# A change to a kernel

A Trainium2 kernel in raw Bass. Each change is traced through the code before it is run; then its result is given, and at the end why.

## The inputs

The reference program's inputs, by name, type and shape:

~~~text
x: float32 [32, 128, 256]
ctx_1024: float32 [32, 128, 256]
L0_xattn_igate_w: float32 [8, 768]
L0_xattn_igate_b: float32 [8]
L0_xattn_fgate_w: float32 [8, 768]
L0_xattn_fgate_b: float32 [8]
L0_xattn_out_w: float32 [256]
L0_ffn_gate_w: float32 [256, 8]
L0_ffn_w1: float32 [8, 256, 1024]
L0_ffn_b1: float32 [8, 1024]
L0_ffn_w2: float32 [8, 1024, 256]
L0_ffn_b2: float32 [8, 256]
~~~

## The kernel

This version passes the check below. Parts that the changes do not touch are left out, as marked.

~~~python
from contextlib import ExitStack
import concourse.bass as bass
from concourse import mybir
ALU = mybir.AluOpType
ACT = mybir.ActivationFunctionType
AX = mybir.AxisListType.X
F32 = mybir.dt.float32
F16 = mybir.dt.float16
BF16 = mybir.dt.bfloat16
I32 = mybir.dt.int32
P = 128
R = 2 * P
EPS = 1e-6
LN_EPS = 1e-5
BIG = 1e30
W_SCALE = 64.0
class Chain:
    def __init__(self, sem, per_step):
        self.sem, self.per_step, self.base, self.n = sem, per_step, 0, 0
    def begin(self, step):
        self.base, self.n = step * self.per_step, 0
    def inc(self, ins):
        self.n += 1
        ins.then_inc(self.sem, 1)
    def wait(self, eng):
        eng.wait_ge(self.sem, self.base + self.n)
    def link(self, eng, ins):
        self.inc(ins)
        self.wait(eng)
    def end(self):
        assert self.n == self.per_step, (self.n, self.per_step)
def build(nc, x, ctx_in, igate_w, igate_b, fgate_w, fgate_b, out_w, gate_w, w1, b1, w2, b2, out):
    NB, S, D = x.shape
    NH = igate_b.shape[0]
    DH = D // NH
    HG = P // DH
    KC = D // P
    NE, _, F = w1.shape
    FC = F // P
    SB = 4
    NSTEP = NB // SB
    T = NB * S
    G = SB * NH
# ... lines 44 to 55 stand in the diff
    ctx_dram = ctx_in.rearrange("(g j) s d -> g s j d", j=SB)
    out_dram = out.rearrange("(g j) s d -> g s j d", j=SB)
    out_rows = out.rearrange("b s d -> (b s) d")
    xf_dram = nc.dram_tensor("xf_rows", (T, D), F32, kind="Internal").ap()
    xf_step = xf_dram.rearrange("(g j s) d -> g s j d", j=SB, s=S)
    scan_dram = nc.dram_tensor("scan_rows", (NSTEP, G, P), F32, kind="Internal").ap()
    table = nc.dram_tensor("expert_table", (TABLE, 2), I32, kind="Internal").ap()
    w1_dram = w1.rearrange("e (k p) f -> (e k) p f", p=P)
    w2_dram = w2.rearrange("e (h c p) d -> (e h) p c d", h=2, p=P)
    NPIECE = NE * 4
    PW = 1024
    assert NPIECE == NB and F == PW and FC * D == 2 * PW
    with ExitStack() as ctx:
# ... lines 69 to 72 left out
        w1s = sb("w1_halves", [P, NE, 2, KC, F], F16)
        w2s = sb("w2_halves", [P, NE, 2, FC, D], F16)
# ... lines 75 to 77 left out
        ctxb = sb("ctx_slots", [P, SB, D])
        normed = sb("normed", [P, SB, D])
        vaug = sb("v_centred_and_one", [P, 2, SB, NH, DH + 1])
        qkT = sb("q_and_k_halves", [P, 2, SB, 2, 2 * KC, P], F16)
        E = sb("decay_slots", [P, SB, NH, P])
        Hs = sb("h_slots", [P, SB, NH, DH + 1])
# ... lines 84 to 93 left out
        wgr = E[:, 2, 0, 0:6 * KC * NH].rearrange("p (c o) -> p c o", c=3 * KC)
        graw = E[:, 3, 0, 0:2 * NH].rearrange("p (a h) -> p a h", a=2)
        b1raw = E[0:NE * FC, 1, 0, :]
        gwr = E[:, 3, 1, 0:KC * NE].rearrange("p (k e) -> p k e", k=KC)
        wg = sb("gate_w_halves", [P, 2, 2 * KC, 2 * NH], F16)
        gw = sb("router_w_halves", [P, 2, KC, NE], F16)
        b1T = sb("b1_turned", [P, NE, FC])
        revidx = sb("rev_index", [P, SB, NE])
        ebase = sb("expert_base", [P, NE])
        tok = sb("token_ids", [P, SB])
        h_flat = sb("routing_work", [P, 5 * SB * NE])
        dl, key, oh1, oh2, dl2 = (
            h_flat[:, n * SB * NE:(n + 1) * SB * NE].rearrange("p (j e) -> p j e", j=SB) for n in range(5))
# ... lines 107 to 113 stand in the diff
        b2r = qkT[:, 0, :, :, :, :].rearrange("p j w c t -> p (j w c t)").bitcast(F32).rearrange(
            "p (e d) -> p e d", e=NE)
        st = sb("bn_parts", [P, SB, 6])
        mv = sb("mean_var", [P, SB, 2])
        ve = sb("var_eps", [P, SB])
        lnv = sb("ln_var", [P, SB])
        rs = sb("rstd", [P, SB])
        nt1 = sb("newton", [P, SB])
        nb = sb("minus_mean_rstd", [P, SB])
# ... lines 123 to 140 left out
        kmax = sb("key_max", [P, SB])
        m2 = sb("top2", [P, SB])
        mask = sb("chosen", [P, SB, NE], BF16)
        p2 = sb("exp_top2", [P, SB])
        den = sb("gate_sum", [P, SB])
        slotf = sb("slot_f", [P, SB, 2])
        sloti = sb("slot_i", [P, SB, 2], I32)
        rec = sb("record", [P, SB, 2, 2], I32)
# ... lines 149 to 158 stand in the diff
        ps_x = ctx.enter_context(nc.psum_tensor("route_bank", [P, 512], F32))
        ps_t = ctx.enter_context(nc.psum_tensor("pv_odd", [P, 512], F32))
        ps_pv = (ps_h, ps_t)
        ps_gate = ps_m[:, 0:G * 2].rearrange("p (j a h) -> p j a h", j=SB, a=2)
        ps_cs = ps_m[:, 64:64 + G]
        ps_aT = ps_m[0:G, 128:128 + P]
        ps_ab = ps_m[:, 256:256 + G]
        ps_log = ps_x[:, 0:SB * NE].rearrange("p (j e) -> p j e", j=SB)
        ps_rank = ps_x[:, 64:64 + SB * NE]
        ps_tot = ps_x[:, 128:128 + NE]
# ... lines 169 to 171 left out
        s_tl = sem("tiles_listed")
        s_ij = sem("tile_numbers")
        c_tl = Chain(sem("tile_list_steps"), 0)
# ... lines 175 to 257 left out
        with nc.Block() as block:
            @block.sync
            def _(sp):
                sp.dma_start(xin[:, :, :], xs_dram[0]).then_inc(s_x, 16)
                sp.dma_start(ctxb[:, :, :], ctx_dram[0]).then_inc(s_ctx, 16)
# ... lines 263 to 268 left out
                sp.sem_inc(s_held, 1)
                sp.dma_start(table.rearrange("(p n) w -> p n w", p=P),
                             stage[:, 0, 0:2 * TB].bitcast(I32).rearrange("p (n w) -> p n w", w=2)).then_inc(s_tab, 16)
                sp.wait_ge(s_tab, 16)
                def weights(n_half, half):
                    src = (w1_dram, w2_dram)[half]
# ... lines 275 to 277 left out
                    sp.dma_start(dst, src[n_half]).then_inc(s_w[half], 16)
                def write_scan(step):
                    g = number(step)
                    sp.wait_ge(s_run, g + 1)
                    sp.sem_inc(s_held, 1)
                    sp.dma_start(scan_dram[g], arun[:, :]).then_inc(s_scan, 16)
                def read_scan(step, free, places):
                    g = number(step)
                    sp.wait_ge(s_scan, (g + 1) * 16)
                    sp.sem_inc(s_held, 1)
                    for j in places:
                        if free:
                            sp.wait_ge(s_pv, g * SB + (j + 1 - SB))
                        sp.sem_inc(s_held, 1)
                        sp.dma_start(E[:, j, :, :],
                                     scan_dram[g, j * NH:j * NH + NH, :].partition_broadcast(P)).then_inc(s_e[j], 16)
                def load_x(step):
                    g = number(step)
                    sp.wait_ge(s_qn, g * SB)
                    sp.sem_inc(s_held, 1)
                    sp.dma_start(xin[:, :, :], xs_dram[g]).then_inc(s_x, 16)
                def load_ctx(step, first):
                    g = number(step)
                    sp.wait_ge(s_tq, g * SB)
                    sp.sem_inc(s_held, 1)
                    sp.wait_ge(s_vc, g)
                    sp.sem_inc(s_held, 1)
                    if not first:
                        sp.wait_ge(s_lg, g - 1)
                    sp.sem_inc(s_held, 1)
                    sp.dma_start(ctxb[:, :, :], ctx_dram[g]).then_inc(s_ctx, 16)
                def write_xf(step):
                    g = number(step)
                    sp.wait_ge(s_xf, (g + 1) * SB)
                    sp.sem_inc(s_held, 1)
                    sp.dma_start(xf_step[g], normed[:, :, :]).then_inc(s_xfo, 16)
                def write_x1(step):
                    g = number(step)
                    sp.wait_ge(s_x1, g + 1)
                    sp.sem_inc(s_held, 1)
# ... lines 318 to 326 left out
                def body(last, step, nxt, after_next):
                    g = number(step)
                    if last is not None:
                        write_xf(last)
                        sp.wait_ge(s_xo, g * 16)
                        sp.sem_inc(s_held, 1)
# ... lines 333 to 336 left out
                    if last is not None:
                        sp.wait_ge(s_lo, g * SB)
                        sp.sem_inc(s_held, 1)
# ... lines 340 to 345 left out
                    sp.sem_inc(s_held, 1)
# ... lines 347 to 350 left out
                    sp.sem_inc(s_held, 1)
                    weights(g * 2 + 1, 1)
                    if nxt is not None:
                        read_scan(nxt, True, range(3, SB))
                        sp.wait_ge(s_lo, g * SB + 3)
                        sp.sem_inc(s_held, 1)
                        weights(g * 2 + 2, 0)
                    write_x1(step)
                    if after_next is not None and not (isinstance(g, int) and g + 3 == NSTEP):
# ... lines 360 to 366 left out
            def _(pool):
                pool.sem_inc(s_rf, 1)
                pool.sem_inc(s_xfo, 16)
                tab0 = stage[:, 0, 0:2 * TB].rearrange("p (n w) -> p n w", w=2)
                pool.iota(tab0[:, :, 0:1].bitcast(I32), [[0, TB]], base=T, channel_multiplier=0).then_inc(s_tab0, 1)
# ... lines 372 to 376 left out
                pool.affine_select(out=ident[:, :], in_=ident[:, :], compare_op=ALU.not_equal, fill=1.0,
                                   base=0, pattern=[[-1, P]], channel_multiplier=1).then_inc(s_cp, 1)
                pool.affine_select(out=tri[:, :], in_=tri[:, :], compare_op=ALU.is_ge, fill=0.0,
                                   base=0, pattern=[[1, P]], channel_multiplier=-1).then_inc(s_cp, 1)
                pool.affine_select(out=tri_s[:, :], in_=tri_s[:, :], compare_op=ALU.is_ge, fill=0.0,
                                   base=-1, pattern=[[1, P]], channel_multiplier=-1).then_inc(s_cp, 1)
# ... lines 383 to 386 left out
                pool.iota(it_rev[:, :, :], [[0, SB], [-1, NE]], base=NE, channel_multiplier=0).then_inc(s_cp, 1)
                pool.iota(it_base[:, :], [[T, NE]], base=0, channel_multiplier=0).then_inc(s_cp, 1)
                pool.iota(it_tok[:, :], [[S, SB]], base=0, channel_multiplier=1).then_inc(s_cp, 1)
                pool.wait_ge(s_tab, 16)
                big = pool.to_reg(BIG)
                def masks(step):
                    g = number(step)
                    for j in range(SB):
                        pool.wait_ge(s_e[j], (g + 1) * 16)
                        pool.sem_inc(s_held, 1)
                        pool.affine_select(out=E[:, j, :, :], in_=E[:, j, :, :], compare_op=ALU.is_ge, fill=big,
                                           base=0, pattern=[[0, NH], [1, P]], channel_multiplier=-1).then_inc(s_em, 1)
                def prologue(step, nxt):
                    masks(step)
                def x1_of(step):
                    g = number(step)
                    pool.wait_ge(s_ho, g + 1)
                    pool.sem_inc(s_held, 1)
                    pool.tensor_tensor(work[:, :, :], work[:, :, :],
                                       outw[:, :].unsqueeze(1).broadcast_to([P, SB, D]), ALU.mult).then_inc(s_hw, 1)
                    pool.wait_ge(s_hw, g + 1)
                    pool.wait_ge(s_xr, (g + 1) * 16)
                    pool.sem_inc(s_held, 1)
                    pool.tensor_tensor(xres[:, :, :], xres[:, :, :], work[:, :, :], ALU.add).then_inc(s_x1, 1)
                def scatter(step):
                    g = number(step)
                    pool.wait_ge(s_rec, g + 1)
                    pool.sem_inc(s_held, 1)
# ... lines 415 to 419 left out
                                oob_is_err=False).then_inc(s_sc, 16)
                    pool.wait_ge(s_sc, (g + 1) * (2 * SB * 16))
                    pool.sem_inc(s_rf, 1)
                def body(last, step, nxt, after_next):
                    if nxt is not None:
                        masks(nxt)
                        x1_of(step)
                    if last is not None:
# ... lines 428 to 434 stand in the diff
            def _(act):
                act.preload_act_table_set("natural_log_exp_and_others")
                for o, gate in ((0, igate_w), (NH, fgate_w)):
                    for r in range(HG):
                        act.dma_start(wraw[o + KC * r:o + KC * r + KC, :], gate[r::HG, :]).then_inc(s_const, 16)
                act.dma_start(b1raw, b1.rearrange("e (c p) -> (e c) p", p=P)).then_inc(s_const, 16)
                def rsqrt_guess(var, ln, y, chain, ready, done, count):
                    act.wait_ge(ready, count)
# ... lines 443 to 447 left out
                def normalize(src, done):
                    for j in range(SB):
                        act.activation(normed[:, j, :], src[:, j, :], ACT.Identity, scale=rs[:, j:j + 1],
# ... lines 451 to 465 left out
                def turned(step, j):
                    g = number(step)
                    act.wait_ge(s_tq, g * SB + j + 1)
                    act.activation(qkT[:, step[1], j, 0, :, :].rearrange("p c t -> p (c t)"), ps_s[:, j, :],
# ... lines 470 to 477 left out
                def exp_minus_max(step):
                    g = number(step)
                    act.wait_ge(s_mld, g + 1)
                    for j in range(SB):
                        ins = act.activation(
                            en[:, step[1], j, :].rearrange("p (u k) -> p k u", u=KC),
                            mld[:, j * NH:(j + 1) * NH].rearrange("p (k u) -> p k u", u=KC), ACT.Exp, scale=-1.0)
                    ins.then_inc(s_en, 1)
                def decay(step, j):
# ... lines 487 to 489 left out
                    for c in range(NH):
                        ins = act.activation(E[:, j, c, :], E[:, j, c, :], ACT.Exp, scale=-1.0,
                                             bias=acol[:, step[1], j * NH + c:j * NH + c + 1])
                    ins.then_inc(s_ee, 1)
                def weights_high(step, n):
# ... lines 495 to 498 left out
                    else:
                        dst = w2s[:, bass.ds(g, 1), 0, q * (FC // 2):(q + 1) * (FC // 2), :].rearrange(
                            "p a c d -> p (a c d)")
                    act.activation(dst, stage[:, half, :], ACT.Copy, scale=W_SCALE).then_inc(s_hi, 1)
                def h_out(step, j, first=False):
# ... lines 504 to 508 left out
                    act.activation(Hs[:, j, :, :], h, ACT.Copy)
# ... lines 510 to 594 left out
            def _(pe):
                pe.wait_ge(s_cp, 10)
                def turn(step, j, first):
# ... lines 598 to 601 left out
                    for c in range(KC):
                        pe.transpose(ps_s[:, j, c * P:(c + 1) * P], normed[:, j, c * P:(c + 1) * P], ident[:, :])
                    for c in range(KC):
                        ins = pe.transpose(ps_s[:, j, (KC + c) * P:(KC + c + 1) * P],
                                           ctxb[:, j, c * P:(c + 1) * P], ident[:, :])
                    ins.then_inc(s_tq, 1)
                def gates(step, first):
# ... lines 609 to 613 left out
                    for j in range(SB):
                        for c in range(2 * KC):
                            for n, (a, b) in enumerate(HALVES):
                                ins = pe.matmul(ps_m[:, j * 2 * NH:(j + 1) * 2 * NH], qkT[:, step[1], j, a, c, :],
                                                wg[:, b, c, :], start=(c == 0 and n == 0),
                                                stop=(c == 2 * KC - 1 and n == 2))
                    ins.then_inc(s_gt, 1)
# ... lines 621 to 629 left out
                def turn_max(step):
                    g = number(step)
                    pe.wait_ge(s_run, g + 1)
                    pe.sem_inc(s_held, 1)
                    pe.transpose(ps_ab, arun[:, :], ident[0:G, 0:G]).then_inc(s_ab, 1)
                def scores(step, j):
                    g = number(step)
                    pe.wait_ge(s_cm, g * SB + j + 1)
                    for u in range(KC):
                        for n, (a, b) in enumerate(HALVES):
                            for k in range(HG):
                                r = slice(DH * k, DH * k + DH)
                                ins = pe.matmul(ps_s[:, k, u * P:(u + 1) * P], qkT[r, step[1], j, a, KC + u, :],
                                                qkT[r, step[1], j, b, u, :], start=(n == 0), stop=(n == 2))
                    ins.then_inc(s_s, 1)
                def times_v(step, j):
# ... lines 646 to 648 left out
                    for u in range(KC):
                        for k in range(HG):
                            h = u * HG + k
                            ins = pe.matmul(ps_pv[j % 2][:, h * (DH + 1):(h + 1) * (DH + 1)], E[:, j, k * KC + u, :],
                                            vaug[:, step[1], j, h, :], start=True, stop=True)
                    ins.then_inc(s_pv, 1)
                def turn_xf(step, r):
# ... lines 656 to 658 left out
                    for j in range(2):
                        for c in range(KC):
                            ins = pe.transpose(ps_x[:, (j * KC + c) * P:(j * KC + c + 1) * P],
                                               normed[:, 2 * r + j, c * P:(c + 1) * P], ident[:, :])
                    ins.then_inc(s_xt, 1)
                def logits(step):
                    g = number(step)
                    pe.wait_ge(s_xl, g * (SB // 2) + SB // 2 + 1)
                    for j in range(SB):
                        for c in range(KC):
                            for n, (a, b) in enumerate(HALVES):
                                ins = pe.matmul(ps_log[:, j, :], xT[:, a, j, c, :], gw[:, b, c, :],
                                                start=(c == 0 and n == 0), stop=(c == KC - 1 and n == 2))
                    ins.then_inc(s_lg, 1)
                def ranks(step):
# ... lines 674 to 680 left out
                    for j in range(SB):
                        ins = pe.matmul(ps_tot, ones[:, :], mask[:, j, :], start=(j == 0), stop=(j == SB - 1))
                    ins.then_inc(s_rk, 1)
                def turn_weights():
                    pe.wait_ge(s_const, 16 * (2 * HG + 5))
                    for c in range(3 * KC):
                        ins = pe.transpose(ps_x[:, 16 * c:16 * c + 16], wraw[:, c * P:(c + 1) * P],
                                           ident[0:2 * NH, 0:2 * NH])
                    ins = pe.transpose(ps_x[:, 256:256 + NE * FC], b1raw, ident[0:NE * FC, 0:NE * FC])
                    ins.then_inc(s_wt, 1)
# ... lines 691 to 733 left out
                pe.sem_inc(s_lg, 1)
                run_steps(pe, prologue, body, epilogue)
            @block.vector
            def _(dve):
                for s, n in ((s_cm, 1), (s_hev, 2), (s_xl, 1)):
                    dve.sem_inc(s, n)
# ... lines 740 to 744 left out
                def stats(c, src, parts, mean_var, var_eps, ready):
# ... lines 746 to 748 left out
                    dve.sem_inc(s_held, 1)
# ... lines 750 to 752 left out
                    dve.tensor_scalar(var_eps[:, :], mean_var[:, :, 1], LN_EPS, None, ALU.add).then_inc(ready, 1)
# ... lines 754 to 757 left out
                def next_norm(step):
# ... lines 759 to 761 left out
                    dve.scalar_tensor_tensor(out=nb[:, :], in0=mv[:, :, 0], scalar=-1.0, in1=rs[:, :],
                                             op0=ALU.mult, op1=ALU.mult).then_inc(s_nb, 1)
                    c_dn.end()
                def centre_v(step):
# ... lines 766 to 768 left out
                    dve.tensor_reduce(vs, ctx_h, AX, ALU.add).then_inc(s_vs, 1)
                    dve.wait_ge(s_vs, number(step) + 1)
                    v = vaug[:, step[1], :, :, :].rearrange("p j h e -> p (j h) e")[:, :, 0:DH]
                    dve.scalar_tensor_tensor(out=v, in0=vs.unsqueeze(2).broadcast_to([P, G, DH]), scalar=-1.0 / DH,
                                             in1=ctx_h, op0=ALU.mult, op1=ALU.add).then_inc(s_vc, 1)
                def q_low(step, j):
                    dve.wait_ge(s_te, number(step) * SB + j + 1)
                    hi, lo = (qkT[:, step[1], j, a, :, :].rearrange("p c t -> p (c t)") for a in range(2))
                    dve.tensor_tensor(lo, ps_s[:, j, :], hi, ALU.subtract).then_inc(s_ql, 1)
                def gate_bias(step):
# ... lines 779 to 787 left out
                    dve.scalar_tensor_tensor(out=nabs[:, :, :], in0=f, scalar=-1.0, in1=f, op0=ALU.mult,
                                             op1=ALU.min).then_inc(s_na, 1)
                def log_f(step):
# ... lines 791 to 793 left out
                    dve.scalar_tensor_tensor(out=lsg[:, :, :], in0=f, scalar=0.0, in1=lsg[:, :, :], op0=ALU.min,
                                             op1=ALU.subtract).then_inc(s_ls, 1)
                def next_a(step):
                    g = number(step)
                    dve.wait_ge(s_cs, g + 1)
                    c_dg.inc(dve.tensor_copy(csb[:, :], ps_cs))
                    dve.tensor_tensor(acol[:, step[1], :].rearrange("p (j h) -> p j h", j=SB), gs[:, :, 0, :],
                                      ps_cs.rearrange("p (j h) -> p j h", j=SB), ALU.subtract).then_inc(s_a, 1)
                def running_max(step, first):
# ... lines 803 to 807 left out
                    dve.tensor_tensor_scan(arun[:, :], ps_aT, low[:, :].broadcast_to([G, P]), -3e38, ALU.max, ALU.max).then_inc(s_run, 1)
                def max_log_decay(step):
# ... lines 810 to 812 left out
                    dve.tensor_tensor(mld[:, :], csb[:, :], ps_ab, ALU.add).then_inc(s_mld, 1)
                    c_dg.end()
                def weights_low(step, n):
# ... lines 816 to 818 left out
                    if half == 0:
                        hi, lo = (w1s[:, bass.ds(e, 1), a, k, :].rearrange("p a f -> p (a f)") for a in range(2))
                    else:
                        hi, lo = (w2s[:, bass.ds(e, 1), a, k * (FC // 2):(k + 1) * (FC // 2), :].rearrange("p a c d -> p (a c d)")
                                  for a in range(2))
                    dve.scalar_tensor_tensor(out=lo, in0=stage[:, half, :], scalar=W_SCALE, in1=hi, op0=ALU.mult,
                                             op1=ALU.subtract).then_inc(s_lo, 1)
                def c_of(step, j):
# ... lines 827 to 829 left out
                    c = E[:, j, :, :].rearrange("p (k u) s -> p k (u s)", u=KC)
                    dve.scalar_tensor_tensor(out=c, in0=ps_s[:, :, 0:KC * P], scalar=QK_SCALE, in1=c,
                                             op0=ALU.mult, op1=ALU.mult).then_inc(s_cm, 1)
                def h_norm(step):
# ... lines 834 to 838 left out
                    c.inc(dve.tensor_reduce(ssq[:, :], sq, AX, ALU.add))
                    rows = Hs[:, :, :, DH]
                    c.link(dve, dve.scalar_tensor_tensor(out=nrm[:, :, :], in0=rows, scalar=-1.0, in1=rows,
                                                         op0=ALU.mult, op1=ALU.max))
                    c.link(dve, dve.tensor_tensor(nrm[:, :, :], nrm[:, :, :], en[:, step[1], :, :], ALU.max))
                    n = nrm[:, :, :].rearrange("p j h -> p (j h)")
                    c.link(dve, dve.tensor_scalar(n, n, EPS, None, ALU.add))
                    c.link(dve, dve.reciprocal(rn[:, :], n))
                    c.link(dve, dve.tensor_tensor(hv[:, :], ssq[:, :], rn[:, :], ALU.mult))
                    c.link(dve, dve.scalar_tensor_tensor(out=hv[:, :], in0=hv[:, :], scalar=1.0 / DH, in1=rn[:, :],
                                                         op0=ALU.mult, op1=ALU.mult))
                    dve.tensor_scalar(hv[:, :], hv[:, :], LN_EPS, None, ALU.add).then_inc(s_hve, 1)
                def h_scaled(step, last):
# ... lines 852 to 855 left out
                    c.link(dve, dve.tensor_tensor(hy[:, :], hy[:, :], rn[:, :], ALU.mult))
                    h = Hs[:, :, :, :].rearrange("p j h e -> p (j h) e")[:, :, 0:DH]
                    dve.tensor_tensor(sq, h, hy[:, :].unsqueeze(2).broadcast_to([P, G, DH]), ALU.mult).then_inc(s_ho, 1)
                    if last:
                        dve.wait_ge(s_ho, g + 1)
                        dve.tensor_tensor(work[:, :, :], work[:, :, :],
                                          outw[:, :].unsqueeze(1).broadcast_to([P, SB, D]), ALU.mult).then_inc(s_hw, 1)
                        dve.wait_ge(s_hw, g + 1)
                        dve.wait_ge(s_xr, (g + 1) * 16)
                        dve.tensor_tensor(xres[:, :, :], xres[:, :, :], work[:, :, :], ALU.add).then_inc(s_x1, 1)
# ... lines 866 to 871 left out
                def x1_norm(step):
                    g, c = number(step), c_dl
                    dve.wait_ge(s_rs2, g + 1)
                    dve.scalar_tensor_tensor(out=nb[:, :], in0=mv[:, :, 0], scalar=-1.0, in1=rs[:, :],
                                             op0=ALU.mult, op1=ALU.mult).then_inc(s_xb, 1)
                def wide(ap):
                    return ap.unsqueeze(2).broadcast_to([P, SB, NE])
                def xf_low(step, r):
                    dve.wait_ge(s_xe, number(step) * (SB // 2) + r + 1)
                    hi, lo = (xT[:, a, 2 * r:2 * r + 2, :, :].rearrange("p j c t -> p (j c t)") for a in range(2))
                    dve.tensor_tensor(lo, ps_x[:, :], hi, ALU.subtract).then_inc(s_xl, 1)
                def choose(step):
                    g, c = number(step), c_dl
                    dve.wait_ge(s_lg, g + 2)
                    c.link(dve, dve.tensor_reduce(m1[:, :], ps_log, AX, ALU.max))
                    c.link(dve, dve.tensor_tensor(dl[:, :, :], ps_log, wide(m1[:, :]), ALU.subtract))
                    c.link(dve, dve.scalar_tensor_tensor(out=key[:, :, :], in0=dl[:, :, :], scalar=0.0,
                                                         in1=revidx[:, :, :], op0=ALU.is_equal, op1=ALU.mult))
                    c.link(dve, dve.tensor_reduce(kmax[:, :], key[:, :, :], AX, ALU.max))
                    c.link(dve, dve.tensor_tensor(oh1[:, :, :], key[:, :, :], wide(kmax[:, :]), ALU.is_equal))
                    c.link(dve, dve.scalar_tensor_tensor(out=dl2[:, :, :], in0=oh1[:, :, :], scalar=-BIG,
                                                         in1=dl[:, :, :], op0=ALU.mult, op1=ALU.add))
                    dve.tensor_reduce(m2[:, :], dl2[:, :, :], AX, ALU.max).then_inc(s_m2, 1)
                    dve.wait_ge(s_m2, g + 1)
                    c.link(dve, dve.tensor_tensor(key[:, :, :], dl2[:, :, :], wide(m2[:, :]), ALU.is_equal))
                    c.link(dve, dve.tensor_tensor(key[:, :, :], key[:, :, :], revidx[:, :, :], ALU.mult))
                    c.link(dve, dve.tensor_reduce(kmax[:, :], key[:, :, :], AX, ALU.max))
                    c.link(dve, dve.tensor_tensor(oh2[:, :, :], key[:, :, :], wide(kmax[:, :]), ALU.is_equal))
                    dve.tensor_tensor(mask[:, :, :], oh1[:, :, :], oh2[:, :, :], ALU.add).then_inc(s_mk, 1)
                def records(step):
# ... lines 902 to 905 left out
                    c.link(dve, dve.tensor_scalar(den[:, :], p2[:, :], 1.0, None, ALU.add))
                    c.link(dve, dve.reciprocal(den[:, :], den[:, :]))
                    c.inc(dve.tensor_copy(recf[:, :, 0, 1], den[:, :]))
                    c.inc(dve.tensor_tensor(recf[:, :, 1, 1], den[:, :], p2[:, :], ALU.mult))
                    for k in range(2):
                        c.inc(dve.tensor_copy(rec[:, :, k, 0], tok[:, :]))
                    c.wait(dve)
                    dve.wait_ge(s_rk, g + 1)
                    c.inc(dve.tensor_scalar(tok[:, :], tok[:, :], float(SB * S), None, ALU.add))
                    c.link(dve, dve.tensor_tensor(rsum[:, :, :], ps_rank.rearrange("p (j e) -> p j e", j=SB),
                                                  fill[:, :].unsqueeze(1).broadcast_to([P, SB, NE]), ALU.add))
                    c.inc(dve.tensor_tensor(fill[:, :], fill[:, :], ps_tot, ALU.add))
                    for oh, t in ((oh1, tmp1), (oh2, tmp2)):
                        c.inc(dve.tensor_tensor(t[:, :, :], oh[:, :, :], rsum[:, :, :], ALU.mult))
                    c.wait(dve)
                    for k, t in enumerate((tmp1, tmp2)):
                        c.inc(dve.tensor_reduce(slotf[:, :, k], t[:, :, :], AX, ALU.add))
# ... lines 923 to 928 left out
                def constants():
                    dve.wait_ge(s_wt, 1)
                    c_cd = Chain(sem("dve_setup"), 0)
                    c_cd.inc(dve.tensor_copy(wgr[:, :, :], ps_x[:, 0:16 * 3 * KC].rearrange("p (c o) -> p c o", c=3 * KC)))
                    for a in range(2):
                        c_cd.inc(dve.tensor_copy(gbias[:, a, :].rearrange("p (k u) -> p k u", u=KC),
                                                 graw[:, a, :].rearrange("p (u k) -> p k u", u=KC)))
                    c_cd.inc(dve.tensor_copy(b1T[:, :, :], ps_x[:, 256:256 + NE * FC].rearrange("p (e c) -> p e c", e=NE)))
                    c_cd.inc(dve.tensor_copy(revidx[:, :, :], it_rev[:, :, :]))
                    c_cd.inc(dve.tensor_copy(ebase[:, :], it_base[:, :]))
                    c_cd.inc(dve.tensor_copy(fill[:, :], it_base[:, :]))
                    c_cd.inc(dve.tensor_copy(tok[:, :], it_tok[:, :]))
                    c_cd.wait(dve)
                    c_cd.link(dve, dve.tensor_tensor(wgr[:, KC:2 * KC, :], wgr[:, KC:2 * KC, :],
                                                     wgr[:, 2 * KC:3 * KC, :], ALU.add))
                    c_cd.link(dve, dve.tensor_scalar(wg[:, 0, :, :], wgr[:, 0:2 * KC, :], W_SCALE, None, ALU.mult))
                    c_cd.link(dve, dve.scalar_tensor_tensor(out=wg[:, 1, :, :], in0=wgr[:, 0:2 * KC, :], scalar=W_SCALE,
                                                            in1=wg[:, 0, :, :], op0=ALU.mult, op1=ALU.subtract))
                    c_cd.link(dve, dve.tensor_scalar(gw[:, 0, :, :], gwr, W_SCALE, None, ALU.mult))
                    c_cd.link(dve, dve.scalar_tensor_tensor(out=gw[:, 1, :, :], in0=gwr, scalar=W_SCALE,
                                                            in1=gw[:, 0, :, :], op0=ALU.mult, op1=ALU.subtract))
                    dve.sem_inc(s_cd, 1)
# ... lines 951 to 1000 left out
                    if last is not None:
                        records(last)
                def epilogue(step):
                    weights_low(step, 3)
                    x1_stats(step)
                    x1_norm(step)
                    xf_low(step, 0)
                    xf_low(step, 1)
# ... lines 1009 to 1037 stand in the diff
        hh = [x.rearrange("p (w c t) -> p w c t", w=2, c=FC) for x in (
            E[:, 2:4, :, :].rearrange("p a c t -> p (a c t)").bitcast(F16),
            qkT[:, 1, :, :, :, :].rearrange("p j w c t -> p (j w c t)"))]
        xh = normed[:, :, :].rearrange("p (a b) d -> p a (b d)", a=2).bitcast(F16).rearrange(
            "p a (w c t) -> p a w c t", w=2, c=KC)
        yo = [x[:, 2 * b:2 * b + 2, :] for x in (ctxb, work) for b in range(2)]
        ps_xt = ps_t
        ps_y = (ps_h, ps_m)
        FQ = FC // 4
        s_ig = [sem(f"gather_ids_in{k}") for k in range(4)]
        s_is = [sem(f"scatter_ids_in{k}") for k in range(4)]
        s_gx = [sem(f"rows_in{k}") for k in range(4)]
# ... lines 1050 to 1054 left out
        s_hhi = sem("gelu_high")
        s_hh = sem("gelu_halves")
        s_l2 = sem("layer2")
        s_yb = sem("rows_with_bias")
        s_y = sem("rows_gated")
        s_add = sem("rows_added")
        s_af = sem("scatter_ids_free")
        L20, Y0, FREE0 = 1, 4, 3
        class Turn:
# ... lines 1064 to 1069 stand in the diff
                return (self.i + ((self.u + ahead) // 4 + 1)) * (16 * dmas)
        def run_turns(eng, turn):
            turn(Turn(0, 0), True, NT)
            with eng.Fori(0, LOOP_TURNS) as i:
                for u in range(1, 5):
                    turn(Turn(i, u), False, NT)
            for t in range(4 * LOOP_TURNS + 1, NT + 1):
                turn(Turn(0, t), False, NT - t)
        with nc.Block() as block:
            @block.sync
            def _(sp):
                sp.wait_ge(s_tl, 2)
                def ids(tr, ahead, dst, sems, wait=None):
                    row = sp.value_load(rowi[0:1, bass.ds(tr.t + ahead, 1)], min_val=0, max_val=PAD_ROW)
                    if wait is not None:
                        wait()
                    sp.dma_start(dst[:, tr.slot(ahead), :, :],
                                 table[bass.ds(row, R), :].rearrange("(b p) w -> p b w", p=P))\
                      .then_inc(sems[tr.slot(ahead)], 16)
                def turn(tr, first, left):
                    if first:
                        for k in range(4):
                            ids(tr, k, ids_g, s_ig)
                        ids(tr, 0, ids_s, s_is)
                    if left > 4:
                        ids(tr, 4, ids_g, s_ig, lambda: sp.wait_ge(s_gx[tr.slot(0)], tr.landed(0, 2)))
                    if left > 1:
# ... lines 1097 to 1104 stand in the diff
                def gather(tr, ahead):
                    k = tr.slot(ahead)
                    pool.wait_ge(s_ig[k], tr.landed(ahead))
                    pool.sem_inc(s_held, 1)
                    for b in range(R // P):
                        pool.indirect_dma_start(xg[:, k, b, :], None, xf_dram,
                                                bass.IndirectOffsetOnAxis(ap=ids_g[:, k, b, 0:1], axis=0),
                                                bounds_check=T - 1, oob_is_err=False).then_inc(s_gx[k], 16)
                def add_rows(tr):
                    k = tr.slot(-1)
                    for b in range(R // P):
                        pool.wait_ge(s_y, tr.t * 2 + (Y0 - 1 + b))
                        pool.sem_inc(s_held, 1)
                        pool.indirect_dma_start(out_rows, bass.IndirectOffsetOnAxis(ap=ids_s[:, k, b, 0:1], axis=0),
                                                yo[k][:, b, :], None, bounds_check=T - 1, oob_is_err=False,
                                                compute_op=ALU.add).then_inc(s_add, 16)
                    pool.wait_ge(s_add, tr.t * (16 * 2))
                    pool.sem_inc(s_af, 1)
                def turn(tr, first, left):
                    if first:
                        for ahead in range(3):
                            gather(tr, ahead)
                    if left > 3:
                        if not first:
                            pool.wait_ge(s_xT, tr.t)
                        gather(tr, 3)
# ... lines 1131 to 1143 stand in the diff
                def layer1(tr, expert, first):
# ... lines 1145 to 1157 stand in the diff
                            ins.then_inc(s_l1, 1)
                def layer2(tr, expert):
                    k = tr.slot(-1)
                    for f in range(FC):
                        if f % FQ == 0:
# ... lines 1163 to 1173 stand in the diff
                def turn(tr, first, left):
                    if first:
                        turn_rows(tr, 0)
                    else:
                        last = pe.value_load(exi[0:1, bass.ds(tr.t - 1, 1)], min_val=0, max_val=NE - 1)
                    if left > 0:
                        expert = pe.value_load(exi[0:1, bass.ds(tr.t, 1)], min_val=0, max_val=NE - 1)
                        pe.wait_ge(s_xh, tr.t + 1)
                        if left > 1:
                            turn_rows(tr, 1)
                        layer1(tr, expert, first)
                    if not first:
                        pe.wait_ge(s_y, tr.t * 2 + (Y0 - 4))
# ... lines 1187 to 1189 left out
            def _(act):
                act.preload_act_table_set("gelu_and_others")
                act.wait_ge(s_tl, 2)
                def turn(tr, first, left):
                    if not left > 0:
                        return
                    expert = act.value_load(exi[0:1, bass.ds(tr.t, 1)], min_val=0, max_val=NE - 1)
                    for q in range(4):
                        if not first:
                            act.wait_ge(s_hh, tr.t * 4 + (q - 3))
# ... lines 1200 to 1206 stand in the diff
            @block.vector
            def _(dve):
                dve.sem_inc(s_y, Y0)
                dve.wait_ge(s_tl, 2)
# ... lines 1211 to 1225 stand in the diff
                def gate_rows(tr, expert):
# ... lines 1227 to 1241 stand in the diff
                    else:
                        expert = dve.value_load(exi[0:1, bass.ds(tr.t - 1, 1)], min_val=0, max_val=NE - 1)
                    if left > 1:
                        if not first:
                            dve.wait_ge(s_l1, tr.t * 4)
                        split_rows(tr, 1)
                    if left > 0:
                        if not first:
# ... lines 1250 to 1272 left out
~~~

## The check

Each version is built for the chip and then run in the instruction-level simulator with its race detector on. The run must end, and the outputs must be finite and agree with the reference within bounds. A version can fail by a data race, a semaphore race, a deadlock, NaN or inf, wrong values, a read of memory that it has not written, or a refusal by the build. The simulator fills memory that was never written with NaN and refuses most reads of bytes that still belong to an earlier tile.

## Change 1, to the kernel above

~~~diff
--- before.py
+++ after.py
@@ -44,12 +44,12 @@
     QK_SCALE = float(DH) ** -0.5
     assert S == P and D == KC * P and NH == KC * HG and NSTEP % 2 == 0
     NT = (2 * T + NE * (R - 1)) // R
-    NL = NT + 2
+    NBIG = max((2 * T - k * (P + 1)) // R + k for k in range(NE + 1))
+    NV = 2 * NE
     PAD_ROW = NE * T
     TABLE = NE * T + R
     TB = TABLE // P
-    LOOP_TURNS = (NT - 3) // 4
-    assert 4 * LOOP_TURNS + 3 == NT
+    LOOP_TURNS = (NBIG - 3) // 4
     HALVES = ((0, 0), (0, 1), (1, 0))
     DVE_NEXT, DVE_GATES, DVE_HERE, DVE_LAST, ACT_NEXT, ACT_HERE, ACT_LAST = 11, 2, 11, 31, 1, 1, 1
     xs_dram = x.rearrange("(g j) s d -> g s j d", j=SB)
@@ -107,7 +107,7 @@
         rsum, tmp1, tmp2 = dl, key, dl2
         it_rev, it_base, it_tok = dl.bitcast(I32), key[:, 0, :].bitcast(I32), oh1[:, 0, 0:SB].bitcast(I32)
         v_flat = vaug[0:1, :, :, :, :].rearrange("p a j h e -> p (a j h e)")
-        exf, pastf, rowf, jf, it_j, rowi, exi = (v_flat[:, n * NL:(n + 1) * NL] for n in range(7))
+        exf, pastf, rowf, jf, it_j, rowi, exi, lastf = (v_flat[:, n * NT:(n + 1) * NT] for n in range(8))
         it_j, rowi, exi = (a.bitcast(I32) for a in (it_j, rowi, exi))
         xT = ctxb[:, :, :].rearrange("p j d -> p (j d)").bitcast(F16).rearrange(
             "p (w j c t) -> p w j c t", w=2, j=SB, c=KC)
@@ -149,10 +149,11 @@
         fill = sb("expert_fill", [P, NE])
         ids_g = sb("ids_for_gather", [P, 4, R // P, 2], I32)
         ids_s = sb("ids_for_scatter", [P, 4, R // P, 2], I32)
-        cntf, cnti, ntf, zer, endf = (v_flat[:, 7 * NL + n * NE:7 * NL + (n + 1) * NE] for n in range(5))
-        cnti = cnti.bitcast(I32)
-        cmpf = Hs[0:1, :, :, :].rearrange("p j h e -> p (j h e)")[:, 0:NL * NE].rearrange(
-            "p (t e) -> p t e", e=NE)
+        ntf, zer, endf, basef, deltaf, cntf, totf, cnti, toti = (
+            v_flat[:, 8 * NT + n * (NV + 1):8 * NT + (n + 1) * (NV + 1)] for n in range(9))
+        cnti, toti = cnti.bitcast(I32), toti.bitcast(I32)
+        cmpf = Hs[0:1, :, :, :].rearrange("p j h e -> p (j h e)")[:, 0:NT * NV].rearrange(
+            "p (t v) -> p t v", v=NV)
         ps_s = ctx.enter_context(nc.psum_tensor("scores", [P, HG, 512], F32))
         ps_h = ctx.enter_context(nc.psum_tensor("pv", [P, 512], F32))
         ps_m = ctx.enter_context(nc.psum_tensor("gate_bank", [P, 512], F32))
@@ -428,7 +429,7 @@
                         scatter(last)
                 def epilogue(step):
                     pool.wait_ge(s_pv, NSTEP * SB)
-                    pool.iota(it_j, [[1, NL]], base=0, channel_multiplier=0).then_inc(s_ij, 1)
+                    pool.iota(it_j, [[1, NT]], base=0, channel_multiplier=0).then_inc(s_ij, 1)
                     scatter(step)
                 run_steps(pool, prologue, body, epilogue)
             @block.scalar
@@ -1009,29 +1010,42 @@
                     choose(step)
                     records(step)
                 run_steps(dve, prologue, body, epilogue)
-                one, c, NJ = slice(0, 1), c_tl, NL
+                one, c = slice(0, 1), c_tl
+                big, small = slice(0, NE), slice(NE, NV)
                 dve.wait_ge(s_ij, 1)
                 c.inc(dve.tensor_copy(jf, it_j))
-                c.inc(dve.memset(zer[:, :], 0.0))
-                c.link(dve, dve.tensor_tensor(cntf[:, :], fill[one, :], ebase[one, :], ALU.subtract))
-                c.link(dve, dve.tensor_scalar(cnti[:, :], cntf[:, :], float(R - 1), None, ALU.add))
-                c.link(dve, dve.tensor_scalar(cnti[:, :], cnti[:, :], R.bit_length() - 1, None,
+                c.inc(dve.memset(zer, 0.0))
+                c.link(dve, dve.tensor_tensor(cntf[:, big], fill[one, :], ebase[one, :], ALU.subtract))
+                c.link(dve, dve.tensor_scalar(cnti[:, big], cntf[:, big], float(P - 1), None, ALU.add))
+                c.inc(dve.tensor_scalar(toti[:, big], cnti[:, big], P.bit_length() - 1, None,
+                                        ALU.logical_shift_right))
+                c.link(dve, dve.tensor_scalar(toti[:, small], cnti[:, big], R.bit_length() - 1, None,
                                               ALU.logical_shift_right))
-                c.link(dve, dve.tensor_copy(ntf[:, :], cnti[:, :]))
-                c.link(dve, dve.tensor_tensor_scan(endf[:, :], ntf[:, :], zer[:, :], 0.0, ALU.add, ALU.add))
-                jw = jf[:, :].unsqueeze(2).broadcast_to([1, NJ, NE])
-                ew = endf[:, :].unsqueeze(1).broadcast_to([1, NJ, NE])
-                nw = ntf[:, :].unsqueeze(1).broadcast_to([1, NJ, NE])
+                c.inc(dve.tensor_copy(ntf[:, big], toti[:, small]))
+                c.link(dve, dve.tensor_copy(totf[:, big], toti[:, big]))
+                c.inc(dve.scalar_tensor_tensor(out=ntf[:, small], in0=ntf[:, big], scalar=-2.0, in1=totf[:, big],
+                                               op0=ALU.mult, op1=ALU.add))
+                c.inc(dve.tensor_copy(basef[:, big], ebase[one, :]))
+                c.inc(dve.scalar_tensor_tensor(out=basef[:, small], in0=ntf[:, big], scalar=float(R),
+                                               in1=ebase[one, :], op0=ALU.mult, op1=ALU.add))
+                c.link(dve, dve.memset(basef[:, NV:NV + 1], float(PAD_ROW)))
+                c.inc(dve.tensor_tensor(deltaf[:, 0:NV], basef[:, 1:NV + 1], basef[:, 0:NV], ALU.subtract))
+                c.link(dve, dve.tensor_tensor_scan(endf[:, 0:NV], ntf[:, 0:NV], zer[:, 0:NV], 0.0, ALU.add, ALU.add))
+                jw = jf[:, :].unsqueeze(2).broadcast_to([1, NT, NV])
+                ew, nw, dw = (a[:, 0:NV].unsqueeze(1).broadcast_to([1, NT, NV]) for a in (endf, ntf, deltaf))
+                wide_t = ctxb[0:1, :, :].rearrange("p j d -> p (j d)")[:, 0:NT * NV].rearrange("p (t v) -> p t v", v=NV)
                 c.link(dve, dve.tensor_tensor(cmpf[:, :, :], jw, ew, ALU.is_ge))
+                c.inc(dve.tensor_tensor(wide_t, cmpf[:, :, :], nw, ALU.mult))
                 c.link(dve, dve.tensor_reduce(exf[:, :], cmpf[:, :, :], AX, ALU.add))
-                c.link(dve, dve.tensor_tensor(cmpf[:, :, :], cmpf[:, :, :], nw, ALU.mult))
-                c.link(dve, dve.tensor_reduce(pastf[:, :], cmpf[:, :, :], AX, ALU.add))
-                c.link(dve, dve.tensor_tensor(rowf[:, :], jf[:, :], pastf[:, :], ALU.subtract))
-                c.link(dve, dve.tensor_scalar(pastf[:, :], exf[:, :], float(NE), float(R), ALU.is_lt, ALU.mult))
-                c.link(dve, dve.tensor_tensor(rowf[:, :], rowf[:, :], pastf[:, :], ALU.mult))
-                c.link(dve, dve.scalar_tensor_tensor(out=rowf[:, :], in0=exf[:, :], scalar=float(T), in1=rowf[:, :],
-                                                     op0=ALU.mult, op1=ALU.add))
-                dve.tensor_copy(rowi[:, :], rowf[:, :]).then_inc(s_tl, 1)
+                c.link(dve, dve.tensor_reduce(pastf[:, :], wide_t, AX, ALU.add))
+                c.link(dve, dve.tensor_tensor(cmpf[:, :, :], cmpf[:, :, :], dw, ALU.mult))
+                c.inc(dve.tensor_reduce(rowf[:, :], cmpf[:, :, :], AX, ALU.add))
+                c.inc(dve.tensor_tensor(jf[:, :], jf[:, :], pastf[:, :], ALU.subtract))
+                c.link(dve, dve.tensor_scalar(lastf[:, :], exf[:, :], float(NV), float(R), ALU.is_lt, ALU.mult))
+                c.inc(dve.tensor_scalar(pastf[:, :], exf[:, :], float(NE), float(-NE), ALU.is_ge, ALU.mult))
+                c.link(dve, dve.tensor_tensor(jf[:, :], jf[:, :], lastf[:, :], ALU.mult))
+                dve.tensor_tensor(rowi[:, :], rowf[:, :], jf[:, :], ALU.add).then_inc(s_tl, 1)
+                c.link(dve, dve.tensor_tensor(exf[:, :], exf[:, :], pastf[:, :], ALU.add))
                 dve.tensor_scalar(exi[:, :], exf[:, :], float(NE - 1), None, ALU.min).then_inc(s_tl, 1)
         xg = xbuf[:, :, :, :].rearrange("p a (q b) d -> p (a q) b d", q=2)
         hf = E[:, 0:2, :, :].rearrange("p a c t -> p (a c t)")
@@ -1064,6 +1078,8 @@
             def __init__(self, i, u):
                 self.i, self.u = i, u
                 self.t = u if isinstance(i, int) and i == 0 else i * 4 + u
+            def rows(self, ahead):
+                return P if isinstance(self.t, int) and self.t + ahead >= NBIG else R
             def slot(self, ahead):
                 return (self.u + ahead) % 4
             def landed(self, ahead, dmas=1):
@@ -1097,8 +1113,6 @@
                         ids(tr, 1, ids_s, s_is, None if first else
                             lambda: sp.wait_ge(s_af, tr.t + (FREE0 - 2)))
                 run_turns(sp, turn)
-                for n in (NT, NT + 1):
-                    sp.wait_ge(s_ig[n % 4], (n // 4 + 1) * 16)
             @block.gpsimd
             def _(pool):
                 pool.sem_inc(s_af, FREE0)
@@ -1131,13 +1145,12 @@
                     if not first:
                         add_rows(tr)
                 run_turns(pool, turn)
-                pool.wait_ge(s_gx[NT % 4], (NT // 4 + 1) * 32)
             @block.tensor
             def _(pe):
                 def turn_rows(tr, ahead):
                     pe.wait_ge(s_gx[tr.slot(ahead)], tr.landed(ahead, 2))
                     for c in range(KC):
-                        for b in range(R // P):
+                        for b in range(tr.rows(ahead) // P):
                             ins = pe.transpose(ps_xt[:, c * R + b * P:c * R + b * P + P],
                                                xg[:, tr.slot(ahead), b, c * P:(c + 1) * P], ident[:, :])
                     ins.then_inc(s_xT, 1)
@@ -1145,13 +1158,13 @@
                     for f in range(FC):
                         if f % FQ == 0 and not first:
                             pe.wait_ge(s_ge, tr.t * 4 + (f // FQ - 3))
-                        o = ps_s[:, f // FQ, (f % FQ) * R:(f % FQ + 1) * R]
+                        o = ps_s[:, f // FQ, (f % FQ) * R:(f % FQ) * R + tr.rows(0)]
                         n = 0
                         for a, parts in ((0, (0, 1)), (1, (0,))):
                             for k in range(KC):
                                 w = w1s[:, bass.ds(expert, 1), a, k, f * P:(f + 1) * P].rearrange("p a f -> p (a f)")
                                 for b in parts:
-                                    ins = pe.matmul(o, w, xh[:, tr.slot(0) % 2, b, k, :], start=(n == 0),
+                                    ins = pe.matmul(o, w, xh[:, tr.slot(0) % 2, b, k, 0:tr.rows(0)], start=(n == 0),
                                                     stop=(n == 3 * KC - 1))
                                     n += 1
                         if f % FQ == FQ - 1:
@@ -1163,11 +1176,11 @@
                             pe.wait_ge(s_hh, tr.t * 4 + (f // FQ - 3))
                         for n, (a, b) in enumerate(HALVES):
                             w = w2s[:, bass.ds(expert, 1), b, f, :].rearrange("p a d -> p (a d)")
-                            for c in range(R // P):
+                            for c in range(tr.rows(-1) // P):
                                 ins = pe.matmul(ps_y[k % 2][:, c * D:(c + 1) * D],
                                                 hh[k % 2][:, a, f, c * P:(c + 1) * P], w,
                                                 start=(f == 0 and n == 0 and c == 0),
-                                                stop=(f == FC - 1 and n == 2 and c == R // P - 1))
+                                                stop=(f == FC - 1 and n == 2 and c == tr.rows(-1) // P - 1))
                     ins.then_inc(s_l2, 1)
                 pe.sem_inc(s_l2, L20)
                 pe.wait_ge(s_tl, 2)
@@ -1200,7 +1213,8 @@
                         act.wait_ge(s_l1, tr.t * 4 + (q + 1))
                         for n in range(FQ):
                             f = q * FQ + n
-                            ins = act.activation(hf[:, f * R:(f + 1) * R], ps_s[:, q, n * R:(n + 1) * R],
+                            ins = act.activation(hf[:, f * R:f * R + tr.rows(0)],
+                                                 ps_s[:, q, n * R:n * R + tr.rows(0)],
                                                  ACT.Gelu, bias=b1T[:, bass.ds(expert, 1), f], scale=1.0 / W_SCALE)
                         ins.then_inc(s_ge, 1)
                 run_turns(act, turn)
@@ -1211,15 +1225,17 @@
                 dve.wait_ge(s_b2, 16)
                 def split_rows(tr, ahead):
                     dve.wait_ge(s_xT, tr.t + (ahead + 1))
-                    src = ps_xt[:, :].rearrange("p (c t) -> p c t", c=KC)
-                    hi, lo = (xh[:, tr.slot(ahead) % 2, w, :, :] for w in range(2))
+                    n = tr.rows(ahead)
+                    src = ps_xt[:, :].rearrange("p (c t) -> p c t", c=KC)[:, :, 0:n]
+                    hi, lo = (xh[:, tr.slot(ahead) % 2, w, :, 0:n] for w in range(2))
                     dve.tensor_copy(hi, src).then_inc(s_xhi, 1)
                     dve.wait_ge(s_xhi, tr.t + (ahead + 1))
                     dve.tensor_tensor(lo, src, hi, ALU.subtract).then_inc(s_xh, 1)
                 def split_gelu(tr, q):
                     dve.wait_ge(s_ge, tr.t * 4 + (q + 1))
                     src = hf[:, q * FQ * R:(q + 1) * FQ * R].rearrange("p (c t) -> p c t", c=FQ)
-                    hi, lo = (hh[tr.slot(0) % 2][:, a, q * FQ:(q + 1) * FQ, :] for a in range(2))
+                    src = src[:, :, 0:tr.rows(0)]
+                    hi, lo = (hh[tr.slot(0) % 2][:, a, q * FQ:(q + 1) * FQ, 0:tr.rows(0)] for a in range(2))
                     dve.tensor_copy(hi, src).then_inc(s_hhi, 1)
                     dve.wait_ge(s_hhi, tr.t * 4 + (q + 1))
                     dve.tensor_tensor(lo, src, hi, ALU.subtract).then_inc(s_hh, 1)
@@ -1227,15 +1243,18 @@
                     k = tr.slot(-1)
                     dve.wait_ge(s_is[k], tr.landed(-1))
                     dve.wait_ge(s_l2, tr.t + L20)
-                    for b in range(R // P):
+                    for b in range(tr.rows(-1) // P):
                         dve.scalar_tensor_tensor(
                             out=yo[k][:, b, :], in0=ps_y[k % 2][:, b * D:(b + 1) * D], scalar=1.0 / W_SCALE,
                             in1=b2r[:, bass.ds(expert, 1), :].rearrange("p a d -> p (a d)"), op0=ALU.mult,
                             op1=ALU.add).then_inc(s_yb, 1)
-                    for b in range(R // P):
+                    for b in range(tr.rows(-1) // P):
                         dve.wait_ge(s_yb, tr.t * 2 + (b - 1))
                         dve.tensor_scalar(yo[k][:, b, :], yo[k][:, b, :], ids_s[:, k, b, 1:2].bitcast(F32), None,
                                           ALU.mult).then_inc(s_y, 1)
+                    if tr.rows(-1) < R:
+                        dve.sem_inc(s_yb, 1)
+                        dve.sem_inc(s_y, 1)
                 def turn(tr, first, left):
                     if first:
                         split_rows(tr, 0)
~~~

### Trace

1. Hunks in order.
 - Constants: NL goes; NBIG and NV come; LOOP_TURNS now derives from NBIG.
 - v_flat slices: eight of NT columns, then nine of NV+1. cmpf on Hs becomes NT*NV.
 - The iota of it_j has NT entries.
 - The tile list is rewritten, with wide_t on ctxb; it touches c_tl and s_tl.
 - Turn.rows is new. The tail waits on s_ig and s_gx are removed.
 - turn_rows, layer1, layer2, the Gelu, split_rows, split_gelu and gate_rows use rows(). gate_rows gains sem_inc on s_yb and s_y.

2. Sizes. F = 1024 gives FC = 8, and FC*D = 2048 gives D = 256 and KC = 2. b2r is 4096 F16 = 2048 F32 = NE*D, so NE = 8, NB = 32 and T = 4096. Eight PSUM banks are filled by HG plus four, so HG = 4, NH = 8 and DH = 32. NT = (8192+2040)//256 = 39. NBIG at k = 8 is 7160//256 + 8 = 35, and k = 7 gives 35 as well. LOOP_TURNS = 8. The loop covers t = 1..32 and the tail covers 33..39.

3. Space of the aliases. v_flat has 2*4*8*33 = 2112 columns, and 8*39 + 9*17 = 465 are used. cmpf needs 624 of 1056 columns. wide_t needs 624 of 1024. All fit.

4. Is ctxb free for wide_t? It is also xT, which `logits` reads. `choose` waits `s_lg, g + 2`, and `choose(step)` stands before the list, so the last logits are complete. The vaug bytes are guarded by the iota's `pool.wait_ge(s_pv, NSTEP * SB)` and then `dve.wait_ge(s_ij, 1)`.

5. List arithmetic. For n = 300: cnti = 427, toti big = 427>>7 = 3, toti small = 427>>8 = 1, and ntf small = 3-2 = 1. That is one tile of 256 and one of 128. For n = 400: 527 gives 4 and 2, so small = 0. For n = 0 both are 0. The sum equals ceil(n/256), so 39 tiles still bound it. The big tiles number floor((n+127)/256) per expert, and a remainder of 129 costs the least, so NBIG = 35 is the bound.

6. Row. rowf is the sum of deltaf over passed groups, which telescopes to basef[exf] because ebase[0] = 0. At exf = 16 it is PAD_ROW, and lastf = 0 cancels the offset. exf in 8..15 loses 8 and gives the expert; 16 gives 8, and `ALU.min` makes it 7. Every one of the 17 basef columns is written before deltaf: big, small, then `basef[:, NV:NV + 1]`.

7. Order inside the list. Could an unwaited `c.inc` be read too early? ntf big is waited by the totf link. basef and ntf small are waited by the memset link. wide_t is waited by the exf link. jf and rowf are waited by the lastf link. pastf is overwritten only after that link, and the jf link covers it before exf is rewritten. Readers elsewhere wait for s_tl at 2. This holds.

8. Lookahead. Loop end t = 32 asks for ids of tile 36. In the tail, t = 33 (left 6) loads 37 and t = 34 (left 5) loads 38; t = 35 stops. Gathers of ahead 3 run to t = 35 (left 4), tile 38. ids_s runs to t = 37, tile 38. landed for t = 35, ahead 3: 38//4 + 1 = 10 rounds of slot 2, tiles 2, 6, ..., 38, which is ten. Every load and gather is now consumed, so the removed waits have nothing left to cover. Symbolic turns reach at most tile 33 in compute, below 35, so rows = R is right there.

9. Width agreement. Tile 35: turn_rows at t = 34 ahead 1 writes columns 0:128 of each c. split_rows reads the same `[:, :, 0:n]`. layer1 reads `0:tr.rows(0)` at t = 35; the Gelu and split_gelu use 128. layer2 at t = 36 has rows(-1) = 128 and c = 0 only. `start=(f == 0 and n == 0 and c == 0)` clears the bank's `has_written` bits, as the Trainium skill's PSUM page describes, and one column group accumulates. No unwritten byte is read.

10. Second half of a small tile. add_rows still scatters b = 1. The small tile starts at 256*nbig and all its rows from 128 on lie past n, so the ids are T and `bounds_check=T - 1` drops them. The stale yo data is harmless: each slot was written at earlier turns. The region does not spill into the next expert, since start + 256 is at most T.

11. gate_rows counts. s_y starts at 4. At t = 36 it stands at 4 + 70 = 74. add_rows waits 72+3 = 75 for b = 0 and 76 for b = 1. The multiply increments once on completion, then `dve.sem_inc(s_yb, 1)` and `dve.sem_inc(s_y, 1)` run, so totals match and no wait starves.

12. Who brings s_y to 75? The multiply is
 `dve.tensor_scalar(yo[k][:, b, :], ...).then_inc(s_y, 1)`,
 which increments on completion. Nothing waits for it before `dve.sem_inc(s_y, 1)`. The Trainium skill's PSUM page states that sequencer-only instructions, semaphore ops among them, wait only for earlier instructions to be dispatched, not completed. So sem_inc can raise s_y from 74 to 75 while the multiply is still writing yo[3][:, 0, :].

13. Does another line close it? Pool's `pool.wait_ge(s_y, tr.t * 2 + (Y0 - 1 + b))` with b = 0 asks for 75 and then the indirect DMA reads yo[k][:, 0, :]. Its later wait for 76 comes after that DMA is issued. The DVE wait on s_yb before the multiply orders only the bias step. The other printed sem_incs that publish work follow a wait, such as `pool.sem_inc(s_rf, 1)` after s_sc and `dve.sem_inc(s_cd, 1)` after a link. This one does not. The wait for 75 can be met by either of two increments, and the same holds at t = 37, 38 and 39.

14. s_yb: its sem_inc follows a wait for 2t-1, the value the bias step gave, so its order is settled. The PE wait for s_y at 2t concerns older turns.

15. Weighing. The list, the widths and the lookahead hold. The one fault is the bare `dve.sem_inc(s_y, 1)` unordered with the multiply's own increment; the consequent early read of yo is the same fault seen as data. The wait that two increments can meet is expected to be reported first, unless the detector treats DVE's queue as completing in order. Forecast: a semaphore race in the tail turns.

Verdict before the run: it fails with a semaphore race (chance of passing: 27 in 100).

### Result

The version failed with a semaphore race.

~~~text
SemaphoreRace: Pool (I-5402) waits for semaphore $202 rows_gated >= 75, which can be met by DVE (I-11427) (incremented it to 75) and also by DVE (I-11429) (incremented it to 76): on hardware the wait may pass after either.
~~~

## Trying a fix

Steps 12 and 13 found this fault. I-11427, which brings `rows_gated` to 75, is the multiply; I-11429, which brings it to 76, is the bare `dve.sem_inc(s_y, 1)`. Pool's wait for 75 is that of `add_rows` at t = 36, with b = 0.

~~~diff
--- before.py
+++ after.py
@@ -1255,4 +1255,5 @@
                     if tr.rows(-1) < R:
                         dve.sem_inc(s_yb, 1)
+                        dve.wait_ge(s_y, tr.t * 2 + (Y0 - 1))
                         dve.sem_inc(s_y, 1)
                 def turn(tr, first, left):
~~~

At t = 36 the new wait asks for 72 + 3 = 75, which the multiply supplies, so the bare increment to 76 comes after it. Turns 37 to 39 ask for 77, 79 and 81 likewise. The multiply depends on nothing that Pool does after its wait, so no deadlock arises, and totals stay. The `s_yb` increment already follows its wait. The remaining risk is wrong values or a later fault that the race hid. Chance of passing: 86 in 100.

The patched version passed the check.

The run confirms that the added wait removes the reported race and that the outputs agree with the reference; the patched version was not run on a chip. The patch cures the fault. In turns 36 to 39 it holds DVE until the multiply completes, before the bare increment, and all of the change stays. The call of `gate_rows` stands in left-out lines, so the turn count behind 75, 77, 79 and 81 rests partly on them.

## Why change 1 failed

The rule comes from the Trainium skill's PSUM page: an increment attached to an engine instruction fires when that instruction completes, while a sequencer-only one waits only for earlier work to be dispatched. Before change 1, both increments of `s_y` in a turn sat on multiplies, and no bare one stood between them and Pool's wait.

A run on a chip could give wrong output: the scatter-add may read rows not yet gated and add wrong values to the output (not run).

The trace in hindsight. Steps 12 and 13 decided it, and they hold. The result settles the doubt in step 15 about whether the detector treats the DVE queue as completing in order: it does not for a bare semaphore increment. The patched version keeps the tile list, widths, lookahead and the `s_yb` increment unchanged, and its pass agrees with steps 3 to 10 and 14 for the simulator. The count in step 11 takes one call of `gate_rows` in each turn from turn 1 on. That call stands in left-out lines, and the message's 75 and 76 agree with the count.

To carry over. When a bare `sem_inc` raises a semaphore that an earlier engine instruction also raises, and another engine waits for the value in between, check that the bare increment is ordered after the increments which that wait counts, or after the wait itself. Queue order does not give this; a wait on the issuing engine for the instruction's completion does.
